# A change to a kernel

A Trainium2 kernel in raw Bass. Each change is traced through the code before it is run; then its result is given, and at the end why.

## The inputs

From the reference program:

~~~python
kernel_name = 'mk_flamingo_gated_d4_seqx_r4_b9c0dd'
~~~

The reference program's inputs, by name, type and shape:

~~~text
x: float32 [4, 1024, 256]
ctx_768: float32 [4, 77, 192]
mask_BxS2_bk0: bool [4, 77]
g_xattn: float32 [4]
g_ffn: float32 [4]
L0_xattn_ln_x_g: float32 [192]
L0_xattn_ln_x_b: float32 [192]
L0_xattn_ln_l_g: float32 [256]
L0_xattn_ln_l_b: float32 [256]
L0_xattn_qn_g: float32 [64]
L0_xattn_kn_g: float32 [64]
L0_xattn_Wq: float32 [256, 256]
L0_xattn_Wkv: float32 [512, 192]
L0_xattn_Wlkv: float32 [512, 256]
L0_xattn_Wo: float32 [256, 256]
L0_xattn_bo: float32 [256]
L0_ffn_router_w: float32 [256, 8]
L0_ffn_router_b: float32 [8]
L0_ffn_expert_w: float32 [8, 256, 256]
L0_ffn_expert_b: float32 [8, 256]
L1_xattn_Wq: float32 [256, 256]
L1_xattn_bq: float32 [256]
L1_xattn_Wk: float32 [192, 256]
L1_xattn_bk: float32 [256]
L1_xattn_Wv: float32 [192, 256]
L1_xattn_bv: float32 [256]
L1_xattn_Wo: float32 [256, 256]
L1_xattn_bo: float32 [256]
L1_ffn_gate_w: float32 [256, 8]
L1_ffn_w1: float32 [8, 256, 128]
L1_ffn_w2: float32 [8, 128, 256]
L1_ffn_w3: float32 [8, 256, 128]
L2_xattn_Wq: float32 [256, 1024]
L2_xattn_Wkv: float32 [192, 2048]
L2_xattn_Wproj: float32 [1024, 256]
L2_xattn_bproj: float32 [256]
L2_ffn_kernel: float32 [256, 256]
L2_ffn_bias: float32 [256]
L2_ffn_a: float32 [256, 16]
L2_ffn_b: float32 [16, 256]
L3_xattn_Wq: float32 [256, 256]
L3_xattn_bq: float32 [256]
L3_xattn_Wk: float32 [192, 256]
L3_xattn_bk: float32 [256]
L3_xattn_Wv: float32 [192, 256]
L3_xattn_bv: float32 [256]
L3_xattn_W1: float32 [256, 512]
L3_xattn_b1: float32 [512]
L3_xattn_W2: float32 [512, 256]
L3_xattn_b2: float32 [256]
L3_ffn_router_w: float32 [8, 256]
L3_ffn_w1: float32 [8, 256, 1024]
L3_ffn_b1: float32 [8, 1024]
L3_ffn_w2: float32 [8, 1024, 256]
L3_ffn_b2: float32 [8, 256]
~~~

## The kernel

This version passes the check below. Parts that the changes do not touch are left out, as marked.

~~~python
from contextlib import ExitStack, contextmanager
import concourse.bass as bass
from concourse import mybir
F32 = mybir.dt.float32
BF16 = mybir.dt.bfloat16
U8 = mybir.dt.uint8
U32 = mybir.dt.uint32
ALU = mybir.AluOpType
ACT = mybir.ActivationFunctionType
AX = mybir.AxisListType
P = 128
B, S, D = 4, 1024, 256
T = S // P
DK = D // P
BLK = 512
NB = S // BLK
TB = BLK // P
M = 77
C = 192
C1 = C - P
E = 8
# ... lines 22 to 34 left out
EPS = 1e-5
# ... lines 36 to 44 left out
def flamingo_kernel(nc, a, out, upto=8):
    ctx = ExitStack()
    with ctx:
        named = []
        def sb(name, shape, dt=F32, stack=ctx):
            named.append(name)
            name = name if stack is ctx else f"{name}_{len(named)}"
            return stack.enter_context(nc.sbuf_tensor(name, shape, dt))
        def sem(name):
            return ctx.enter_context(nc.semaphore(name))
        psum = ctx.enter_context(nc.psum_tensor("psum", [P, 8 * 512], F32))
        def bank(i, n=512):
            return psum[:, 512 * i:512 * i + n]
# ... lines 58 to 70 left out
                def _(sp):
                    sp.sem_clear(range(old[0].num, old[-1].num + 1))
# ... lines 73 to 76 left out
        ident = sb("ident", [P, P])
# ... lines 78 to 82 left out
        tg = sb("tg", [P, 8])
        neg_half = sb("neg_half", [P, 16])
# ... lines 85 to 95 left out
        xn = sb("xn", [P, T, D])
        xT = sb("xT", [P, DK, S])
# ... lines 98 to 110 left out
        e0_b = wsb("e0_b", [E, D])
        w1_q = wsb("w1_q", [P, DK, D])
        w1_k = wsb("w1_k", [P, 2, D])
        w1_v = wsb("w1_v", [P, 2, D])
# ... lines 115 to 124 left out
        w3_q = wsb("w3_q", [P, DK, D])
        w3_k = wsb("w3_k", [P, 2, D])
        w3_v = wsb("w3_v", [P, 2, D])
# ... lines 128 to 130 left out
        def col(name, k=0):
            return cols[:, COLS[name] + k:COLS[name] + k + 1]
        def row(name):
            return rows[:, ROWS[name] * D:(ROWS[name] + 1) * D]
# ... lines 135 to 215 left out
            def _(act):
                loaded(act, "cols")
                act.activation(tg[:, :], cols[:, COLS["gates"]:COLS["gates"] + 8], ACT.Tanh).then_inc(tanhed, 1)
# ... lines 219 to 244 left out
        def tiles_of(c):
            return range(c * TB, (c + 1) * TB)
        def tok(t):
# ... lines 248 to 308 stand in the diff
                    loaded(pe, group)
                    def turn_tile(t):
                        if t >= 2:
                            pe.wait_ge(evac, per * (t - 1))
                        for k in range(chunks):
# ... lines 314 to 321 stand in the diff
                            pe.wait_ge(updated, t - 1)
                        for k in range(chunks):
# ... lines 324 to 332 stand in the diff
                        for i in range(per):
                            n = min(4, chunks - 4 * i)
# ... lines 335 to 348 stand in the diff
                    for t in range(T):
# ... lines 350 to 364 stand in the diff
        def probs(n):
            return xn[:, 2 * (n % NPT):2 * (n % NPT) + 2, :].rearrange("p t d -> p (t d)")
        def load_stage(b):
            with stage("load", 11) as (block, (xs, cs, ms, stated, added, powed, normed, masked, turned,
# ... lines 369 to 407 left out
                def _(pool):
                    pool.wait_ge(stated, 2)
                    pool.tensor_scalar(rs[:, 0:1], mv[:, 1:2], EPS, None, ALU.add).then_inc(added, 1)
                    pool.wait_ge(added, 1)
                    pool.tensor_tensor(rs[:, 1:2], rs[:, 0:1], neg_half[0:M, 0:1], ALU.pow).then_inc(powed, 1)
                @block.tensor
                def _(pe):
                    pe.wait_ge(cs, 16)
                    pe.transpose(bank(0, M), c_tok[:, 0:P], ident[0:M, 0:M])
                    pe.transpose(bank(1, M)[0:C1, :], c_tok[:, P:C], ident[0:M, 0:M]).then_inc(turned, 1)
                    pe.wait_ge(normed, 1)
                    pe.transpose(bank(2, M), c_nrm[:, 0:P], ident[0:M, 0:M])
                    pe.transpose(bank(3, M)[0:C1, :], c_nrm[:, P:C], ident[0:M, 0:M]).then_inc(turned, 1)
                @block.scalar
                def _(act):
# ... lines 423 to 426 left out
                    act.activation(cnT[:, 0, :], bank(2, M), ACT.Identity, bias=col("ln_x_b", 0),
                                   scale=col("ln_x_g", 0)).then_inc(evac, 1)
                    act.activation(cnT[0:C1, 1, :], bank(3, M)[0:C1, :], ACT.Identity,
                                   bias=col("ln_x_b", 1)[0:C1, :], scale=col("ln_x_g", 1)[0:C1, :]).then_inc(evac, 1)
        NK0 = T + 1
        KEYS0 = S + M
# ... lines 433 to 440 stand in the diff
                fl = sb("fl", [P, NK0, 2 * H0], stack=tmp)
                ri = sb("ri", [P, NK0, 2 * H0], stack=tmp)
# ... lines 443 to 551 left out
                def _(pool):
# ... lines 553 to 555 left out
                    for j in range(NK0):
                        n = key_rows(j)
                        h = 0 if j < T else H0
                        pool.wait_ge(summed, j + 1)
                        pool.tensor_scalar(fl[0:n, j, h:], ss[0:n, j, h:], 1.0 / DH0, 1e-16, ALU.mult,
                                           ALU.max).then_inc(floored, 1)
# ... lines 562 to 567 stand in the diff
                mx = sb("mx", [P, 2, TB], stack=tmp)
# ... lines 569 to 684 left out
        def chained(dve, step):
            count = [0]
            def chain(op):
                count[0] += 1
                op.then_inc(step, 1)
                dve.wait_ge(step, count[0])
# ... lines 691 to 698 stand in the diff
                wt = sb("wt", [P, T, E], stack=tmp)
                s1 = sb("s1", [P, 5, T], stack=tmp)
                wT = sb("wT", [E, T, P], stack=tmp)
                PAIRS = E // 2
                NBK = 5
                @block.tensor
                def _(pe):
                    loaded(pe, "e0")
                    for t in range(T):
                        for k in range(DK):
# ... lines 709 to 714 stand in the diff
                            if n >= NBK:
                                pe.wait_ge(added, 2 * (n - NBK + 1))
                            for k in range(DK):
# ... lines 718 to 735 stand in the diff
                    act.activation(ex[:, :, :], lg[:, :, :], ACT.Exp).then_inc(exped, 1)
                    act.wait_ge(turned, 1)
                    act.activation(wT[:, 0:TB, :], bank(5)[0:E, :].rearrange("p (t q) -> p t q", q=P),
# ... lines 739 to 744 stand in the diff
                    total, inverse, best, order, gate = (s1[:, i, :] for i in range(5))
                    dve.wait_ge(logged, 1)
# ... lines 747 to 759 left out
                    for t in range(T):
                        for e in range(E):
                            n = t * E + e
                            dve.wait_ge(mm_done, n // 2 + 1)
                            if e:
                                dve.wait_ge(added, n)
# ... lines 766 to 778 stand in the diff
                one2 = sb("one2", [P, T, E], stack=tmp)
                wt = sb("wt", [P, T, E], stack=tmp)
# ... lines 781 to 787 left out
                def _(pe):
# ... lines 789 to 809 left out
                    def down_pair(n):
# ... lines 811 to 817 left out
                        mm.then_inc(down, 1)
                    for n in range(N + 3):
                        if n < N:
                            up(n)
                        if 2 <= n < N + 2:
# ... lines 823 to 828 stand in the diff
                    act.activation(ex[:, :, :], lg[:, :, :], ACT.Exp).then_inc(exped, 1)
                    act.wait_ge(weighted, 1)
                    def evacuate(n):
                        act.wait_ge(turned, n + 1)
# ... lines 833 to 836 left out
                    for n in range(N + 2):
                        if n < N:
                            t, p = divmod(n, PAIRS)
                            act.wait_ge(up_done, n + 1)
                            if n >= 2:
                                act.wait_ge(gated_h, n - 1)
                            for i in range(2):
                                e = 2 * p + i
                                act.activation(sl[:, n % 2, i, :], bank(n % 3)[:, i * D:i * D + P], ACT.Silu,
# ... lines 846 to 851 stand in the diff
                    total, inverse, best, order, gate = (s1[:, i, :] for i in range(5))
                    dve.wait_ge(logged, 1)
                    chain(dve.tensor_copy(lg[:, :, :], bank(7, T * E).rearrange("p (t e) -> p t e", e=E)))
                    chain(dve.tensor_reduce(total, lg[:, :, :], AX.X, ALU.max))
                    dve.tensor_tensor(lg[:, :, :], lg[:, :, :], over(total), ALU.subtract).then_inc(centred, 1)
# ... lines 857 to 865 left out
                    dve.tensor_tensor(wt[:, :, :], one1[:, :, :], over(inverse), ALU.mult).then_inc(weighted, 1)
                    dve.wait_ge(weighted, 1)
                    def update(t):
# ... lines 869 to 874 stand in the diff
                        if n >= 2:
                            dve.wait_ge(turned, n - 1)
# ... lines 877 to 882 left out
                        op.then_inc(gated_h, 1)
                        if n >= PAIRS + 2 and n % PAIRS == 2:
# ... lines 885 to 892 stand in the diff
                    loaded(pe, group)
                    for g in range(G):
                        for kc, r in enumerate((P, C1 + 1)):
# ... lines 896 to 914 left out
                def _(act):
                    for i in range(G * NB):
                        g, c = divmod(i, NB)
                        act.wait_ge(q_done, i + 1)
                        act.activation(qT[:, g, blk(c)], bank(i % 2), ACT.Identity,
                                       bias=col(bq, g)).then_inc(q_evac, 1)
# ... lines 921 to 942 left out
                def _(pool):
                    for g in range(G):
                        pool.tensor_copy(vbig[:, :, g, DH1::DH1 + 1], head_of_row[:, :, :])
                    for i in range(G * NB):
# ... lines 947 to 952 stand in the diff
                HALF = GM // 2
# ... lines 954 to 986 left out
                def _(act):
                    for c in range(NB):
                        act.wait_ge(turned, c + 1)
                        act.activation(shift[:, blk(c)], bank(6 + c)[0:H1, :], ACT.Copy,
                                       scale=-1.0).then_inc(shifted, 1)
# ... lines 992 to 1056 left out
        def clipped_attend_stage(name, qT, kbd, vbig, shift, o_tok):
            with stage(name, 7) as (block, (sdone, clipped, shifted, edone, pv, recd, ok)), ExitStack() as tmp:
# ... lines 1059 to 1108 left out
                def _(dve):
# ... lines 1110 to 1129 left out
                    for n in range(total):
# ... lines 1131 to 1138 left out
                        if n >= len(CH) + 3 and (n - 3) % len(CH) == 0:
                            normalise((n - 3) // len(CH) - 1)
                    subtract(total - 1)
# ... lines 1142 to 1148 stand in the diff
                    for j in range(KC2):
                        for kc, r in enumerate((P, C1)):
                            mm = pe.matmul(bank(j // 4)[:, (j % 4) * M:(j % 4 + 1) * M], w2_kv[0:r, kc, tok(j)],
                                           ctxT[0:r, kc, :], start=(kc == 0), stop=(kc == 1))
                    mm.then_inc(k_done, 1)
# ... lines 1154 to 1160 left out
                def _(act):
                    act.wait_ge(k_done, 1)
                    for i in range(2):
                        for p in range(2):
                            r = slice(DH2 * p, DH2 * (p + 1))
                            act.activation(kT[r, 8 * i + p:8 * i + 8:2, :],
                                           bank(i, 4 * M)[r, :].rearrange("p (j m) -> p j m", m=M),
                                           ACT.Copy).then_inc(k_evac, 1)
# ... lines 1169 to 1178 left out
                def _(pool):
                    pool.memset(v_aug[:, :, :], 1.0).then_inc(cleared, 1)
                    pool.memset(xn[:, :, :], 0.0).then_inc(cleared, 1)
                    pool.wait_ge(cleared, 2)
                    pool.wait_ge(k_evac, 4)
                    for p in range(2):
# ... lines 1185 to 1194 stand in the diff
                oT = sb("oT2", [P, 2, KC2, P], stack=tmp)
                mx = sb("mx", [P, TB, 2], stack=tmp)
# ... lines 1197 to 1201 left out
                def _(pe):
# ... lines 1203 to 1283 left out
                    for u in range(UNITS):
# ... lines 1285 to 1292 left out
                            queries(u + 2)
                        if u + 1 < UNITS:
# ... lines 1295 to 1300 stand in the diff
                        act.wait_ge(q_done, u + 1)
                        if u >= 3:
                            act.wait_ge(sdone, 2 * (u - 2))
                            act.wait_ge(q_bf, u - 2)
# ... lines 1305 to 1320 left out
                    for u in range(UNITS):
# ... lines 1322 to 1330 left out
                        if u + 2 < UNITS:
                            queries(u + 2)
# ... lines 1333 to 1338 stand in the diff
                        pool.wait_ge(q_evac, u + 1)
# ... lines 1340 to 1345 stand in the diff
                        for i in range(2):
                            dve.wait_ge(scored, 2 * u + i + 1)
                            if u:
                                dve.wait_ge(turned, u)
# ... lines 1350 to 1369 left out
                    def update(c):
                        high_half(c * TB)
                        for t in tiles_of(c):
                            if t % TB + 1 < TB:
                                high_half(t + 1)
# ... lines 1375 to 1380 stand in the diff
                            largest(u + 1)
                        if u and u % KC2 == 0:
                            update(u // KC2 - 1)
                        outputs(u, 0)
# ... lines 1385 to 1391 stand in the diff
                    loaded(pe, "lora")
                    for c in range(NB):
# ... lines 1394 to 1397 left out
                    for t in range(T):
                        if t >= 4:
                            pe.wait_ge(updated, t - 3)
                        for k in range(DK):
                            pe.matmul(bank(2 + t % 4, D), xT[:, k, tok(t)], wq8[:, k, :], start=(k == 0), stop=False)
# ... lines 1403 to 1421 stand in the diff
                @block.tensor
                def _(pe):
# ... lines 1424 to 1429 left out
                    for c in range(NB):
# ... lines 1431 to 1440 left out
                        for t in tiles_of(c):
                            if t >= 2:
                                pe.wait_ge(updated, t - 1)
                            for m in range(HC):
# ... lines 1445 to 1450 stand in the diff
                        for k in range(DK):
                            act.wait_ge(turned, DK * c + k + 1)
                            act.activation(oT[:, k, blk(c)], bank(DK * c + k), ACT.Copy).then_inc(evac, 1)
                    for c in range(NB):
                        if c:
                            act.wait_ge(summed, TB * c)
                        for m in range(HC):
                            n = c * HC + m
# ... lines 1459 to 1470 stand in the diff
                lg = sb("lg", [P, T, E], stack=tmp)
                ex = sb("ex", [P, T, E], stack=tmp)
                onehot = sb("onehot", [P, T, E], stack=tmp)
                before = sb("before", [P, T + 1, E], stack=tmp)
# ... lines 1475 to 1478 left out
                def _(sp):
                    sp.dma_start(residual.rearrange("(b t p) d -> b p t d", p=P, t=T)[bass.ds(b, 1)]
                                 .rearrange("o p t d -> p (o t) d"), x[:, :, :]).then_inc(saved, 16)
                    sp.wait_ge(saved, 16)
# ... lines 1483 to 1495 left out
                def _(act):
                    act.wait_ge(centred, 1)
                    act.activation(ex[:, :, :], lg[:, :, :], ACT.Exp).then_inc(exped, 1)
# ... lines 1499 to 1536 left out
                def _(pool):
                    pool.wait_ge(placed, 1)
                    for t in range(T):
                        pool.indirect_dma_start(out=slots_in, out_offset=bass.IndirectOffsetOnAxis(
                            ap=to[:, t:t + 1], axis=0), in_=xn[:, t, :], in_offset=None,
                            bounds_check=SLOTS - 1, oob_is_err=False).then_inc(sent, 16)
                    pool.wait_ge(sent, b * (16 * T) + 16 * T)
# ... lines 1544 to 1591 left out
                def _(act):
                    for n in range(2 * FC):
                        half, f = divmod(n, FC)
                        act.wait_ge(up_done, n + 1)
                        act.activation(hT[:, f, half * HALF:(half + 1) * HALF], bank(4 + n % 2, HALF), ACT.Gelu,
                                       bias=b1[:, f:f + 1]).then_inc(gelued, 1)
# ... lines 1598 to 1623 left out
                def _(sp):
                    sp.dma_start(x[:, :, :], residual.rearrange(of_batch, p=P, t=T)[bass.ds(b, 1)]
                                 .rearrange("o p t d -> p (o t) d")).then_inc(xs, 16)
                    sp.wait_ge(summed, T)
                    sp.dma_start(out.rearrange(of_batch, p=P, t=T)[bass.ds(b, 1)]
                                 .rearrange("o p t d -> p (o t) d"), x[:, :, :]).then_inc(stored, 16)
                    sp.wait_ge(stored, 16)
# ... lines 1631 to 1641 left out
                def _(pool):
                    pool.wait_ge(indexed, 1)
                    for t in range(T):
                        pool.indirect_dma_start(out=got[:, t, :], out_offset=None, in_=slots_out,
                                                in_offset=bass.IndirectOffsetOnAxis(ap=idx[:, t:t + 1], axis=0),
                                                bounds_check=SLOTS - 1, oob_is_err=True).then_inc(fetched[t], 16)
        def small_buffers(stack):
            return (sb("qT1", [P, G, S], stack=stack), sb("qTb1", [P, G, S], BF16, stack=stack),
                    sb("kbd", [P, G, GM], stack=stack), sb("kbdb", [P, G, GM], BF16, stack=stack),
                    sb("vbig", [P, len(CH), G, VW], stack=stack), sb("shift1", [H1, S], BF16, stack=stack))
# ... lines 1652 to 1658 stand in the diff
                qTb = sb("qTb0", [P, DK, S], BF16, stack=tmp)
                kTb = sb("kTb0", [P, DK, KEYS0 + 3], BF16, stack=tmp)
                v_aug = sb("v0", [P, NK0, H0, 2 * DH0], stack=tmp)
                qkv0_stage(qT, kT, qTb, kTb, v_aug)
# ... lines 1663 to 1683 stand in the diff
                    v_aug = sb("v2", [P, H2, DH2 + 1], stack=tmp)
# ... lines 1685 to 1702 stand in the diff
                    @block.sync
                    def _(sp):
                        sp.dma_start(out.rearrange("(b t p) d -> b p t d", p=P, t=T)[bass.ds(b, 1)]
                                     .rearrange("o p t d -> p (o t) d"), x[:, :, :]).then_inc(dumped, 16)
                        sp.wait_ge(dumped, 16)
                        for group in loads:
                            loaded(sp, group)
# ... lines 1710 to 1720 left out
                    def _(sp):
                        expert_loads(sp, 0, bufs[0], loading)
                        sp.wait_ge(loading, 16 * 5)
# ... lines 1724 to 1773 left out
~~~

## The check

Each version is built for the chip and then run in the instruction-level simulator with its race detector on. The run must end, and the outputs must be finite and agree with the reference within bounds. A version can fail by a data race, a semaphore race, a deadlock, NaN or inf, wrong values, a read of memory that it has not written, or a refusal by the build. The simulator fills memory that was never written with NaN and refuses most reads of bytes that still belong to an earlier tile.

## Change 1, to the kernel above

~~~diff
--- before.py
+++ after.py
@@ -248,61 +248,115 @@
             return slice(t * P, (t + 1) * P)
         def blk(c):
             return slice(c * BLK, (c + 1) * BLK)
-        def norm_stage(name, bias_row=None, double=False):
-            with stage(name, 10) as (block, (stated, varied, added, powed, normed, turned, evac,
-                                             biased, s2, s3)), ExitStack() as tmp:
+        NORM_SEMS = 7
+        class Norm:
+            def __init__(self, sems, stack):
+                self.stated, self.varied, self.added, self.powed, self.normed, self.turned, self.evac = sems
+                self.st = sb("st", [P, T, 6], stack=stack)
+                self.mv = sb("mv", [P, T, 2], stack=stack)
+                self.rs = sb("rs", [P, 2, T], stack=stack)
+            def vector(self, dve, t):
+                dve.bn_stats(self.st[:, t, :], x[:, t, :]).then_inc(self.stated, 1)
+                if t:
+                    self.aggregate(dve, t - 1)
+                if t == TB:
+                    self.normalise(dve, 0)
+                if t == T - 1:
+                    self.aggregate(dve, t)
+                    self.normalise(dve, 1)
+            def aggregate(self, dve, t):
+                dve.wait_ge(self.stated, t + 1)
+                dve.bn_aggr(self.mv[:, t, :], self.st[:, t, :]).then_inc(self.varied, 1)
+            def normalise(self, dve, c):
+                dve.wait_ge(self.powed, c + 1)
+                for t in tiles_of(c):
+                    dve.tensor_scalar(xn[:, t, :], x[:, t, :], self.mv[:, t, 0:1], self.rs[:, 1, t:t + 1],
+                                      ALU.subtract, ALU.mult).then_inc(self.normed, 1)
+            def gpsimd(self, pool):
+                for c in range(NB):
+                    ts = slice(c * TB, (c + 1) * TB)
+                    pool.wait_ge(self.varied, TB * (c + 1))
+                    pool.tensor_scalar(self.rs[:, 0, ts], self.mv[:, ts, 1], EPS, None, ALU.add).then_inc(self.added, 1)
+                    pool.wait_ge(self.added, c + 1)
+                    pool.tensor_tensor(self.rs[:, 1, ts], self.rs[:, 0, ts], neg_half[:, ts],
+                                       ALU.pow).then_inc(self.powed, 1)
+            def tensor(self, pe):
+                for c in range(NB):
+                    for t in tiles_of(c):
+                        pe.wait_ge(self.normed, t + 1)
+                        for k in range(DK):
+                            pe.transpose(bank(DK * c + k)[:, tok(t % TB)], xn[:, t, tok(k)],
+                                         ident[:, :]).then_inc(self.turned, 1)
+            def scalar(self, act):
+                for c in range(NB):
+                    act.wait_ge(self.turned, DK * TB * (c + 1))
+                    for k in range(DK):
+                        act.activation(xT[:, k, blk(c)], bank(DK * c + k), ACT.Copy).then_inc(self.evac, 1)
+        def add_bias(pool, name, biased):
+            for t in range(T):
+                pool.tensor_tensor(x[:, t, :], x[:, t, :], row(name), ALU.add).then_inc(biased, 1)
+        def first_norm_stage():
+            with stage("norm0", 7) as (block, (stated, varied, added, powed, normed, turned, evac)), \
+                    ExitStack() as tmp:
                 st = sb("st", [P, T, 6], stack=tmp)
                 mv = sb("mv", [P, T, 2], stack=tmp)
                 rs = sb("rs", [P, 2, T], stack=tmp)
-                rounds = 2 if double else 1
+                ROUNDS = 2 * NB
                 @block.vector
                 def _(dve):
-                    for r in range(rounds):
+                    def stats(n):
+                        r, c = divmod(n, NB)
                         src = x if r == 0 else xn
                         if r:
-                            dve.wait_ge(normed, T * r)
-                        for t in range(T):
+                            dve.wait_ge(normed, TB * (n - NB + 1))
+                        for i, t in enumerate(tiles_of(c)):
                             dve.bn_stats(st[:, t, :], src[:, t, :]).then_inc(stated, 1)
-                        for t in range(T):
-                            dve.wait_ge(stated, T * r + t + 1)
+                        for i, t in enumerate(tiles_of(c)):
+                            dve.wait_ge(stated, TB * n + i + 1)
                             dve.bn_aggr(mv[:, t, :], st[:, t, :]).then_inc(varied, 1)
-                        dve.wait_ge(powed, r + 1)
-                        for t in range(T):
+                    def normalise(n):
+                        r, c = divmod(n, NB)
+                        src = x if r == 0 else xn
+                        dve.wait_ge(powed, n + 1)
+                        for t in tiles_of(c):
                             dve.tensor_scalar(xn[:, t, :], src[:, t, :], mv[:, t, 0:1], rs[:, 1, t:t + 1],
                                               ALU.subtract, ALU.mult).then_inc(normed, 1)
+                    stats(0)
+                    stats(1)
+                    normalise(0)
+                    stats(2)
+                    normalise(1)
+                    stats(3)
+                    normalise(2)
+                    normalise(3)
                 @block.gpsimd
                 def _(pool):
-                    for r in range(rounds):
-                        pool.wait_ge(varied, T * (r + 1))
-                        pool.tensor_scalar(rs[:, 0, :], mv[:, :, 1], EPS, None, ALU.add).then_inc(added, 1)
-                        pool.wait_ge(added, r + 1)
-                        pool.tensor_tensor(rs[:, 1, :], rs[:, 0, :], neg_half[:, 0:T], ALU.pow).then_inc(powed, 1)
-                    if bias_row is not None:
-                        pool.wait_ge(normed, T)
-                        for t in range(T):
-                            pool.tensor_tensor(x[:, t, :], x[:, t, :], row(bias_row),
-                                               ALU.add).then_inc(biased, 1)
+                    for n in range(ROUNDS):
+                        c = n % NB
+                        ts = slice(c * TB, (c + 1) * TB)
+                        pool.wait_ge(varied, TB * (n + 1))
+                        pool.tensor_scalar(rs[:, 0, ts], mv[:, ts, 1], EPS, None, ALU.add).then_inc(added, 1)
+                        pool.wait_ge(added, n + 1)
+                        pool.tensor_tensor(rs[:, 1, ts], rs[:, 0, ts], neg_half[:, ts], ALU.pow).then_inc(powed, 1)
                 @block.tensor
                 def _(pe):
-                    for c in range(NB):
-                        for t in tiles_of(c):
-                            pe.wait_ge(normed, T * (rounds - 1) + t + 1)
-                            for k in range(DK):
-                                pe.transpose(bank(DK * c + k)[:, tok(t % TB)], xn[:, t, tok(k)],
-                                             ident[:, :]).then_inc(turned, 1)
+                    for t in range(T):
+                        pe.wait_ge(normed, T + t + 1)
+                        for k in range(DK):
+                            pe.transpose(bank(DK * (t // TB) + k)[:, tok(t % TB)], xn[:, t, tok(k)],
+                                         ident[:, :]).then_inc(turned, 1)
                 @block.scalar
                 def _(act):
                     for c in range(NB):
                         act.wait_ge(turned, DK * TB * (c + 1))
                         for k in range(DK):
-                            if double:
-                                act.activation(xT[:, k, blk(c)], bank(DK * c + k), ACT.Identity,
-                                               bias=col("ln_l_b", k), scale=col("ln_l_g", k)).then_inc(evac, 1)
-                            else:
-                                act.activation(xT[:, k, blk(c)], bank(DK * c + k), ACT.Copy).then_inc(evac, 1)
-        def project_stage(name, o_tok, w, group, chunks, gate, c0=0, count=T):
-            with stage(name, 4) as (block, (turned, evac, summed, updated)), ExitStack() as tmp:
+                            act.activation(xT[:, k, blk(c)], bank(DK * c + k), ACT.Identity,
+                                           bias=col("ln_l_b", k), scale=col("ln_l_g", k)).then_inc(evac, 1)
+        def project_stage(name, o_tok, w, group, chunks, gate):
+            with stage(name, 4 + NORM_SEMS) as (block, (turned, evac, summed, updated, *sems)), \
+                    ExitStack() as tmp:
                 oT = sb("oT", [P, 2, chunks, P], stack=tmp)
+                norm = Norm(sems, tmp)
                 per = (chunks + 3) // 4
                 @block.tensor
                 def _(pe):
@@ -314,8 +368,8 @@
                             pe.transpose(bank(per * (t % 2) + k // 4)[:, tok(k % 4)], o_tok[:, t, tok(k)],
                                          ident[:, :]).then_inc(turned, 1)
                     turn_tile(0)
-                    for t in range(count):
-                        if t + 1 < count:
+                    for t in range(T):
+                        if t + 1 < T:
                             turn_tile(t + 1)
                         pe.wait_ge(evac, per * (t + 1))
                         if t >= 2:
@@ -324,9 +378,10 @@
                             mm = pe.matmul(bank(6 + t % 2, D), oT[:, t % 2, k, :], w[:, k, :],
                                            start=(k == 0), stop=(k == chunks - 1))
                         mm.then_inc(summed, 1)
+                    norm.tensor(pe)
                 @block.scalar
                 def _(act):
-                    for t in range(count):
+                    for t in range(T):
                         act.wait_ge(turned, chunks * (t + 1))
                         if t >= 2:
                             act.wait_ge(summed, t - 1)
@@ -335,14 +390,21 @@
                             act.activation(oT[:, t % 2, 4 * i:4 * i + n, :],
                                            bank(per * (t % 2) + i, n * P).rearrange("p (k q) -> p k q", q=P),
                                            ACT.Copy).then_inc(evac, 1)
+                    norm.scalar(act)
                 @block.vector
                 def _(dve):
-                    for t in range(count):
+                    for t in range(T):
                         dve.wait_ge(summed, t + 1)
-                        dve.scalar_tensor_tensor(out=x[:, c0 + t, :], in0=bank(6 + t % 2, D), scalar=tg[:, gate:gate + 1],
-                                                 in1=x[:, c0 + t, :], op0=ALU.mult, op1=ALU.add).then_inc(updated, 1)
+                        dve.scalar_tensor_tensor(out=x[:, t, :], in0=bank(6 + t % 2, D), scalar=tg[:, gate:gate + 1],
+                                                 in1=x[:, t, :], op0=ALU.mult, op1=ALU.add).then_inc(updated, 1)
+                        dve.wait_ge(updated, t + 1)
+                        norm.vector(dve, t)
+                @block.gpsimd
+                def _(pool):
+                    norm.gpsimd(pool)
         def project_T_stage(name, oT, w, group, chunks, gate):
-            with stage(name, 2) as (block, (summed, updated)):
+            with stage(name, 2 + NORM_SEMS) as (block, (summed, updated, *sems)), ExitStack() as tmp:
+                norm = Norm(sems, tmp)
                 @block.tensor
                 def _(pe):
                     loaded(pe, group)
@@ -350,15 +412,24 @@
                         if t >= 4:
                             pe.wait_ge(updated, t - 3)
                         for k in range(chunks):
-                            mm = pe.matmul(bank(t % 4, D), oT[:, k, tok(t)], w[:, k, :],
+                            mm = pe.matmul(bank(4 + t % 4, D), oT[:, k, tok(t)], w[:, k, :],
                                            start=(k == 0), stop=(k == chunks - 1))
                         mm.then_inc(summed, 1)
+                    norm.tensor(pe)
+                @block.scalar
+                def _(act):
+                    norm.scalar(act)
+                @block.gpsimd
+                def _(pool):
+                    norm.gpsimd(pool)
                 @block.vector
                 def _(dve):
                     for t in range(T):
                         dve.wait_ge(summed, t + 1)
-                        dve.scalar_tensor_tensor(out=x[:, t, :], in0=bank(t % 4, D), scalar=tg[:, gate:gate + 1],
+                        dve.scalar_tensor_tensor(out=x[:, t, :], in0=bank(4 + t % 4, D), scalar=tg[:, gate:gate + 1],
                                                  in1=x[:, t, :], op0=ALU.mult, op1=ALU.add).then_inc(updated, 1)
+                        dve.wait_ge(updated, t + 1)
+                        norm.vector(dve, t)
         def halves(h):
             return (slice(64 * (h % 2), 64 * (h % 2) + 64), slice(64 - 64 * (h % 2), 128 - 64 * (h % 2)))
         NPT = 4
@@ -433,8 +504,8 @@
         def key_rows(j):
             return P if j < T else M
         def qkv0_stage(qT, kT, qTb, kTb, v_aug):
-            with stage("qkv0", 11) as (block, (qk_done, v_done, squared, summed, floored, powed, normed, turned,
-                                               evac, v_evac, cleared)), ExitStack() as tmp:
+            with stage("qkv0", 12) as (block, (qk_done, v_done, squared, summed, floored, powed, normed, turned,
+                                               evac, v_evac, cleared, biased)), ExitStack() as tmp:
                 sq = xn[:, 0:4, :].rearrange("p (i z) d -> p i (z d)", i=2)
                 qk = xn[:, 4:8, :].rearrange("p (i z) d -> p i (z d)", i=2)
                 ss = sb("ss", [P, NK0, 2 * H0], stack=tmp)
@@ -562,6 +633,7 @@
                         pool.wait_ge(floored, j + 1)
                         pool.tensor_tensor(ri[0:n, j, h:], fl[0:n, j, h:], neg_half[0:n, h:2 * H0],
                                            ALU.pow).then_inc(powed, 1)
+                    add_bias(pool, "bo0", biased)
         def attend0_stage(qT, kT, qTb, kTb, v_aug, oT):
             with stage("attend0", 9) as (block, (scored, maxed, turned, shifted, sdone, edone, pv, ok,
                                                  recd)), ExitStack() as tmp:
@@ -691,8 +763,10 @@
                 return count[0]
             return chain
         def moe0_stage():
-            with stage("moe0", 10) as (block, (logged, centred, exped, step, weighted, turned, wt_ready,
-                                               mm_done, added, bias_done)), ExitStack() as tmp:
+            with stage("moe0", 11 + NORM_SEMS) as (block, (logged, centred, exped, step, weighted, turned, wt_ready,
+                                                           mm_done, added, bias_done, updated, *sems)), \
+                    ExitStack() as tmp:
+                norm = Norm(sems, tmp)
                 lg = sb("lg", [P, T, E], stack=tmp)
                 ex = sb("ex", [P, T, E], stack=tmp)
                 onehot = sb("onehot", [P, T, E], stack=tmp)
@@ -709,6 +783,18 @@
                             mm = pe.matmul(bank(6)[:, E * t:E * (t + 1)], xT[:, k, tok(t)], r0[:, k, :],
                                            start=(k == 0), stop=(k == DK - 1))
                     mm.then_inc(logged, 1)
+                    def turn_weights():
+                        pe.wait_ge(weighted, 1)
+                        for u in range(T):
+                            mm = pe.transpose(bank(5 if u < TB else 7)[0:E, tok(u % TB)], wt[:, u, :], ident[:, :])
+                        mm.then_inc(turned, 1)
+                    def bias(t):
+                        if t == 0:
+                            pe.wait_ge(wt_ready, 2)
+                        if t >= 2:
+                            pe.wait_ge(updated, t - 1)
+                        pe.matmul(bank(5 + t % 2, D), wT[:, t, :], e0_b[:, :], start=True,
+                                  stop=True).then_inc(bias_done, 1)
                     for t in range(T):
                         for p in range(PAIRS):
                             n = t * PAIRS + p
@@ -718,18 +804,13 @@
                                 mm = pe.matmul(bank(n % NBK), xT[:, k, tok(t)], e0[:, k, 512 * p:512 * (p + 1)],
                                                start=(k == 0), stop=(k == DK - 1))
                             mm.then_inc(mm_done, 1)
-                        if t == 0:
-                            pe.wait_ge(weighted, 1)
-                            for u in range(T):
-                                mm = pe.transpose(bank(5 if u < TB else 7)[0:E, tok(u % TB)], wt[:, u, :],
-                                                  ident[:, :])
-                            mm.then_inc(turned, 1)
-                    pe.wait_ge(wt_ready, 2)
-                    for t in range(T):
-                        if t >= 2:
-                            pe.wait_ge(added, 2 * T * PAIRS + t - 1)
-                        pe.matmul(bank(5 + t % 2, D), wT[:, t, :], e0_b[:, :], start=True,
-                                  stop=True).then_inc(bias_done, 1)
+                            if n == NBK - 1:
+                                turn_weights()
+                            if t and p == 1:
+                                bias(t - 1)
+                    bias(T - 1)
+                    pe.wait_ge(updated, T)
+                    norm.tensor(pe)
                 @block.scalar
                 def _(act):
                     act.wait_ge(centred, 1)
@@ -739,6 +820,10 @@
                                    ACT.Copy).then_inc(wt_ready, 1)
                     act.activation(wT[:, TB:T, :], bank(7)[0:E, :].rearrange("p (t q) -> p t q", q=P),
                                    ACT.Copy).then_inc(wt_ready, 1)
+                    norm.scalar(act)
+                @block.gpsimd
+                def _(pool):
+                    norm.gpsimd(pool)
                 @block.vector
                 def _(dve):
                     chain = chained(dve, step)
@@ -766,13 +851,16 @@
                             dve.scalar_tensor_tensor(out=x[:, t, :], in0=bank(n // 2 % NBK)[:, e % 2 * D:(e % 2 + 1) * D],
                                                      scalar=wt[:, t, e:e + 1], in1=x[:, t, :],
                                                      op0=ALU.mult, op1=ALU.add).then_inc(added, 1)
-                    dve.wait_ge(added, T * E)
-                    for t in range(T):
                         dve.wait_ge(bias_done, t + 1)
-                        dve.tensor_tensor(x[:, t, :], bank(5 + t % 2, D), x[:, t, :], ALU.add).then_inc(added, 1)
+                        dve.wait_ge(added, E * (t + 1))
+                        dve.tensor_tensor(x[:, t, :], bank(5 + t % 2, D), x[:, t, :], ALU.add).then_inc(updated, 1)
+                        dve.wait_ge(updated, t + 1)
+                        norm.vector(dve, t)
         def moe1_stage():
-            with stage("moe1", 12) as (block, (logged, centred, exped, step, weighted, up_done, silued, gated_h,
-                                               turned, evac, down, updated)), ExitStack() as tmp:
+            with stage("moe1", 12 + NORM_SEMS) as (block, (logged, centred, exped, step, weighted, up_done, silued,
+                                                           gated_h, turned, evac, down, updated, *sems)), \
+                    ExitStack() as tmp:
+                norm = Norm(sems, tmp)
                 lg = sb("lg", [P, T, E], stack=tmp)
                 ex = sb("ex", [P, T, E], stack=tmp)
                 one1 = sb("one1", [P, T, E], stack=tmp)
@@ -823,6 +911,7 @@
                             turn_pair(n - 2)
                         if n >= 3:
                             down_pair(n - 3)
+                    norm.tensor(pe)
                 @block.scalar
                 def _(act):
                     act.wait_ge(centred, 1)
@@ -846,6 +935,10 @@
                                                scale=wt[:, t, e:e + 1]).then_inc(silued, 1)
                         if n >= 2:
                             evacuate(n - 2)
+                    norm.scalar(act)
+                @block.gpsimd
+                def _(pool):
+                    norm.gpsimd(pool)
                 @block.vector
                 def _(dve):
                     chain = chained(dve, step)
@@ -869,6 +962,8 @@
                         dve.wait_ge(down, PAIRS * (t + 1))
                         dve.scalar_tensor_tensor(out=x[:, t, :], in0=bank(5 + t % 2, D), scalar=tg[:, 5:6],
                                                  in1=x[:, t, :], op0=ALU.mult, op1=ALU.add).then_inc(updated, 1)
+                        dve.wait_ge(updated, t + 1)
+                        norm.vector(dve, t)
                     for n in range(N):
                         t, p = divmod(n, PAIRS)
                         dve.wait_ge(silued, 2 * (n + 1))
@@ -885,8 +980,8 @@
                             update(t - 1)
                     update(T - 1)
         VW = HG * (DH1 + 1)
-        def small_prepare_stage(name, group, wq, wk, wv, bq, qT, qTb, kbd, kbdb, vbig):
-            with stage(name, 7) as (block, (q_done, q_evac, k_done, k_evac, v_done, v_evac, ones_done)), \
+        def small_prepare_stage(name, group, bias_row, wq, wk, wv, bq, qT, qTb, kbd, kbdb, vbig):
+            with stage(name, 7) as (block, (q_done, q_evac, k_done, k_evac, v_done, v_evac, biased)), \
                     ExitStack() as tmp:
                 @block.tensor
                 def _(pe):
@@ -947,6 +1042,7 @@
                         g, c = divmod(i, NB)
                         pool.wait_ge(q_evac, i + 1)
                         pool.tensor_copy(qTb[:, g, blk(c)], qT[:, g, blk(c)])
+                    add_bias(pool, bias_row, biased)
         def small_shift_stage(name, qTb, kbdb, shift, clip):
             with stage(name, 5) as (block, (scored, maxed, capped, turned, shifted)), ExitStack() as tmp:
                 mx = sb("mx", [P, T, H1], stack=tmp)
@@ -1142,7 +1238,7 @@
                     normalise(NB * G - 1)
         KC2 = H2 * DH2 // P
         def kv2_stage(kT, kTb, v_aug):
-            with stage("kv2", 5) as (block, (k_done, k_evac, v_done, v_evac, cleared)):
+            with stage("kv2", 6) as (block, (k_done, k_evac, v_done, v_evac, cleared, biased)):
                 @block.tensor
                 def _(pe):
                     loaded(pe, "w2")
@@ -1185,10 +1281,12 @@
                         r = slice(DH2 * p, DH2 * (p + 1))
                         pool.tensor_copy(kTb[r, :, :], kT[r, p::2, :]).then_inc(cleared, 1)
                     pool.wait_ge(cleared, 4)
+                    add_bias(pool, "bproj", biased)
         def attend2_stage(kT, kTb, v_aug):
-            with stage("attend2", 17) as (block, (q_done, q_evac, q_bf, scored, maxed, turned, shifted, sdone,
-                                                  edone, pv, recd, ok, o_turned, o_low, o_high, summed,
-                                                  updated)), ExitStack() as tmp:
+            with stage("attend2", 17 + NORM_SEMS) as (block, (
+                    q_done, q_evac, q_bf, scored, maxed, turned, shifted, sdone, edone, pv, recd, ok, o_turned,
+                    o_low, o_high, summed, updated, *sems)), ExitStack() as tmp:
+                norm = Norm(sems, tmp)
                 qT = sb("qT2", [P, 3, BLK], stack=tmp)
                 qTb = sb("qTb2", [P, 3, BLK], BF16, stack=tmp)
                 o_tok = sb("o2", [P, TB, H2 * DH2], stack=tmp)
@@ -1295,6 +1393,7 @@
                             turn_max(u + 1)
                         values(u, 1)
                     project(NB - 1)
+                    norm.tensor(pe)
                 @block.scalar
                 def _(act):
                     def queries(u):
@@ -1333,6 +1432,7 @@
                         if u + 1 < UNITS:
                             shift_rows(u + 1)
                     low_half(NB - 1)
+                    norm.scalar(act)
                 @block.gpsimd
                 def _(pool):
                     for u in range(UNITS):
@@ -1340,6 +1440,7 @@
                         if u >= 3:
                             pool.wait_ge(scored, 2 * (u - 2))
                         pool.tensor_copy(qTb[:, u % 3, :], qT[:, u % 3, :]).then_inc(q_bf, 1)
+                    norm.gpsimd(pool)
                 @block.vector
                 def _(dve):
                     def largest(u):
@@ -1375,6 +1476,8 @@
                             dve.wait_ge(summed, t + 1)
                             dve.scalar_tensor_tensor(out=x[:, t, :], in0=bank(6 + t % 2, D), scalar=tg[:, 2:3],
                                                      in1=x[:, t, :], op0=ALU.mult, op1=ALU.add).then_inc(updated, 1)
+                            dve.wait_ge(updated, t + 1)
+                            norm.vector(dve, t)
                     largest(0)
                     for u in range(UNITS):
                         if u + 1 < UNITS:
@@ -1385,7 +1488,9 @@
                         outputs(u, 1)
                     update(NB - 1)
         def lora_stage():
-            with stage("lora", 4) as (block, (a_done, a_evac, summed, updated)), ExitStack() as tmp:
+            with stage("lora", 5 + NORM_SEMS) as (block, (a_done, a_evac, summed, updated, biased, *sems)), \
+                    ExitStack() as tmp:
+                norm = Norm(sems, tmp)
                 lowT = sb("lowT", [16, NB, BLK], stack=tmp)
                 @block.tensor
                 def _(pe):
@@ -1403,19 +1508,30 @@
                         pe.wait_ge(a_evac, t // TB + 1)
                         pe.matmul(bank(2 + t % 4, D), lowT[:, t // TB, tok(t % TB)], lora_b[:, :], start=False,
                                   stop=True).then_inc(summed, 1)
+                    norm.tensor(pe)
                 @block.scalar
                 def _(act):
                     for c in range(NB):
                         act.wait_ge(a_done, c + 1)
                         act.activation(lowT[:, c, :], bank(c)[0:16, :], ACT.Copy).then_inc(a_evac, 1)
+                    norm.scalar(act)
+                @block.gpsimd
+                def _(pool):
+                    add_bias(pool, "bias2", biased)
+                    norm.gpsimd(pool)
                 @block.vector
                 def _(dve):
                     for t in range(T):
                         dve.wait_ge(summed, t + 1)
+                        dve.wait_ge(biased, t + 1)
                         dve.scalar_tensor_tensor(out=x[:, t, :], in0=bank(2 + t % 4, D), scalar=tg[:, 6:7],
                                                  in1=x[:, t, :], op0=ALU.mult, op1=ALU.add).then_inc(updated, 1)
+                        dve.wait_ge(updated, t + 1)
+                        norm.vector(dve, t)
         def mlp3_stage(o_tok):
-            with stage("mlp3", 6) as (block, (turned, evac, h_done, h_evac, summed, updated)), ExitStack() as tmp:
+            with stage("mlp3", 6 + NORM_SEMS) as (block, (turned, evac, h_done, h_evac, summed, updated, *sems)), \
+                    ExitStack() as tmp:
+                norm = Norm(sems, tmp)
                 oT = sb("oT", [P, DK, S], stack=tmp)
                 hT = sb("hT", [P, 2 * DK, BLK], stack=tmp)
                 HC = 2 * DK
@@ -1445,6 +1561,7 @@
                                 mm = pe.matmul(bank(6 + t % 2, D), hT[:, m, tok(t % TB)], w3_2[:, m, :],
                                                start=(m == 0), stop=(m == HC - 1))
                             mm.then_inc(summed, 1)
+                    norm.tensor(pe)
                 @block.scalar
                 def _(act):
                     for c in range(NB):
@@ -1459,12 +1576,18 @@
                             act.wait_ge(h_done, n + 1)
                             act.activation(hT[:, m, :], bank(4 + n % 2), ACT.Relu, bias=col("b1_3", m)
                                            ).then_inc(h_evac, 1)
+                    norm.scalar(act)
+                @block.gpsimd
+                def _(pool):
+                    norm.gpsimd(pool)
                 @block.vector
                 def _(dve):
                     for t in range(T):
                         dve.wait_ge(summed, t + 1)
                         dve.scalar_tensor_tensor(out=x[:, t, :], in0=bank(6 + t % 2, D), scalar=tg[:, 3:4],
                                                  in1=x[:, t, :], op0=ALU.mult, op1=ALU.add).then_inc(updated, 1)
+                        dve.wait_ge(updated, t + 1)
+                        norm.vector(dve, t)
         def dispatch_stage(b):
             with stage("dispatch", 9) as (block, (logged, centred, exped, step, chosen, counted, kept_x, placed,
                                                    saved)), ExitStack() as tmp:
@@ -1652,7 +1775,7 @@
         with nc.Fori(0, B) as b:
             at_start = turn[0]
             load_stage(b)
-            norm_stage("norm0", bias_row="bo0", double=True)
+            first_norm_stage()
             with ExitStack() as tmp:
                 qT = sb("qT0", [P, DK, S], stack=tmp)
                 kT = sb("kT0", [P, H0, KEYS0 + 3], stack=tmp)
@@ -1663,21 +1786,17 @@
                 attend0_stage(qT, kT, qTb, kTb, v_aug, xT)
             project_T_stage("project0", xT, w0_o, "w0", DK, 0)
             if upto > 1:
-                norm_stage("norm1")
                 moe0_stage()
             if upto > 2:
-                norm_stage("norm2", bias_row="bo1")
                 with ExitStack() as tmp:
                     small = small_buffers(tmp)
-                    small_prepare_stage("prepare1", "w1", w1_q, w1_k, w1_v, "bq1", *small[:5])
+                    small_prepare_stage("prepare1", "w1", "bo1", w1_q, w1_k, w1_v, "bq1", *small[:5])
                     small_shift_stage("shift1", small[1], small[3], small[5], True)
                     clipped_attend_stage("attend1", small[0], small[2], small[4], small[5], xn)
                 project_stage("project1", xn, w1_o, "w1", DK, 1)
             if upto > 3:
-                norm_stage("norm3")
                 moe1_stage()
             if upto > 4:
-                norm_stage("norm4", bias_row="bproj")
                 with ExitStack() as tmp:
                     kT = sb("kT2", [P, H2, M], stack=tmp)
                     kTb = sb("kTb2", [P, KC2, M], BF16, stack=tmp)
@@ -1685,18 +1804,15 @@
                     kv2_stage(kT, kTb, v_aug)
                     attend2_stage(kT, kTb, v_aug)
             if upto > 5:
-                norm_stage("norm5", bias_row="bias2")
                 lora_stage()
             if upto > 6:
-                norm_stage("norm6", bias_row="b2_3")
                 with ExitStack() as tmp:
                     small = small_buffers(tmp)
-                    small_prepare_stage("prepare3", "w3", w3_q, w3_k, w3_v, "bq3", *small[:5])
+                    small_prepare_stage("prepare3", "w3", "b2_3", w3_q, w3_k, w3_v, "bq3", *small[:5])
                     small_shift_stage("shift3", small[1], small[3], small[5], False)
                     small_attend_stage("attend3", small[0], small[2], small[4], small[5], xn)
                 mlp3_stage(xn)
             if upto > 7:
-                norm_stage("norm7")
                 dispatch_stage(b)
             else:
                 with stage("dump", 1) as (block, (dumped,)):
~~~

### Trace

1. Hunks in order.
- Norm code: `norm_stage` is replaced by a class `Norm` (7 semaphores, buffers `st`, `mv`, `rs`, PSUM banks 0-3, writes `xn` and `xT`), `add_bias`, and a half-wise `first_norm_stage`.
- `project_stage` loses `c0`/`count` and appends a norm. `project_T_stage` moves from banks 0-3 to 4-7 and appends a norm.
- `qkv0`, `small_prepare_stage` and `kv2` gain pool bias additions. `ones_done` becomes `biased`.
- `moe0` moves the weight transposes to `n == NBK - 1`, interleaves the bias matmuls, adds `updated` and a norm.
- `moe1`, `attend2`, `lora` and `mlp3` append norms; `lora` also adds its bias.
- The driver drops seven `norm_stage` calls.

2. Does `first_norm_stage` keep its counts? The vector order is stats 0, 1, normalise 0, stats 2, normalise 1, stats 3, normalise 2, 3. stats(2) waits `normed` >= 4*(2-2+1) = 4 and stats(3) waits 8, so round 1 reads finished `xn`. `stated` reaches 4, 8, 12, 16 in the order waited for. Pool's n=2 overwrites `rs[:, :, 0:4]` only after `varied` >= 12, and those increments follow the vector wait on `normed` 4, so normalise(0) has finished reading. `mv` is rewritten by stats(2) after `powed` 1 and `normed` 4. PE waits `normed` >= 9 for t=0 and 13 for t=4, both increments of round 1. `neg_half[:, ts]` is inside its 16 columns, shape [P, 4] like its partners.

3. `Norm.vector` by hand. t=0: stats only. t=1..3: stats, aggregate(t-1). t=4: stats(4), aggregate(3), which makes `varied` 4; pool gives `powed` 1, then normalise(0). t=7: aggregate(6), aggregate(7), `varied` 8, `powed` 2, normalise(1). No wait precedes its own producer. Every caller waits `updated` >= t+1 before stats read `x[:, t]`. `st` to `bn_aggr` is covered by `wait_ge(self.stated, t + 1)`, and `mv` to normalise passes through `varied` and `powed`.

4. `project_stage` has `o_tok = xn` in project1. Could normalise(0) overwrite tiles not yet transposed? It runs after `summed` >= 5, and PE issues turn_tile(0..5) before that matmul. The matmul also waited `evac` >= 5, which followed `turned`, so tiles 0-3 are read. normalise(1) follows `summed` 8. Banks: `per` = 1, so 0 and 1 are evacuated before the last matmul through `pe.wait_ge(evac, per * (t + 1))`, and 6/7 are apart from the norm's banks.

5. `project_T_stage` reads `xT` as `oT`, and `norm.scalar` writes `xT`. Its `turned` >= 8 wait needs transposes that PE issues after all eight projections. The Trainium skill's TensorE page states that matmuls start and complete in program order, so the reads are finished. Banks 4-7 and 0-3 do not meet.

6. `moe0`, possible cycle? n=4 (t=1, p=0) uses bank 4 with no `added` wait; turn_weights then waits `weighted`, which the vector engine raises before any expert product. n=5 waits `added` >= 2, then bias(0) waits `wt_ready` 2. Vector at tile 0 has raised `added` to 8 and waits `bias_done` 1, so it is released. Middle trip t=4, n=17: PE needs `added` >= 26 while vector can reach 32 before it needs bias(3); bias(3) needs `updated` 2, already given. Last: bias(7) needs `updated` 6, then tile 7 finishes.

7. `moe0` banks. Bias(0) writes bank 5 after ACT read it (`wt_ready`). Bias(1) writes bank 6 after the logits copy, which precedes `weighted`. Bias(t) waits `updated` t-1, so tile t-2, the same bank, has been read. Banks 0-4 are read by the vector engine until tile 7, and `pe.wait_ge(updated, T)` stands before `norm.tensor`. `added` now counts 8 per tile only: `wait_ge(added, E * (t + 1))` and `wait_ge(added, n)` agree with that.

8. `moe1` has no such explicit wait. Do old readers of banks 0-2 remain? The up banks are `n % 3`, read by ACT (`silued`) and then by the gating ops, whose `gated_h` precedes the turn and down pairs. The waits inside turn_pair and down_pair are left out. Independently, `norm.tensor` waits `normed` >= 1. Vector reaches normalise(0) in update(4), called from the loop at n = 22, so this alone does not cover pairs up to 31. The PE order through down_pair(31) does, provided its omitted evacuation wait exists, as its data requires.

9. `attend2`: probabilities may live in `xn`. update(0) only handles t=0..3 and never normalises. normalise(0) falls in update(1), after `outputs(u, 1)` of the last unit, so the value products have read `xn`. PE's norm transposes wait on `normed` and so follow all vector reads of banks. ACT's `low_half` must finish before the last tile's products in project(1), whose wait is left out but is needed for its operand. Pool reaches `norm.gpsimd` only after its unit loop, which does not depend on the final update.

10. `lora`: `a` uses banks 0-1, with `a_evac` 2 awaited by PE. Outputs use banks 2-5. Transposes to banks 2-3 wait `normed` >= 5, after vector has waited for `updated` 8. `biased` >= t+1 orders pool's write of `x[:, t]` before the vector update.

11. `mlp3`: ACT evacuates banks 0-3 of both halves before any hidden layer, so the transposes of `xn` come first in the order the printed side shows. h uses 4-5 and outputs 6-7. normalise(0) follows `summed` 5, in half 1, whose h needs the second half of `oT`. No overlap with unread `xn`.

12. Moved bias adds: `bo0` in `qkv0`, `bo1` in prepare1, `bproj` in `kv2`, `b2_3` in prepare3. Each comes after the norm that must see unbiased `x` and one or more stages before the next update. None of the printed lines of those stages reads `x`. Values are unchanged. Operands are SBUF fp32, legal for pool.

13. Names and counts. Unpacking: 11 names in moe0, 12 in moe1, 17 in attend2, 5 in lora, 6 in mlp3, 4 and 2 in the projections, each plus 7. `ones_done` has no increment in the printed pool code; hidden uses cannot be seen. attend2 now requests 24 semaphores where the previous maximum was 17; the stage allocator is left out. Stage count falls by seven, and `at_start` handling is left out, though the `upto` options already change that count. Buffer growth is 192+64+64 = 320 bytes per partition, small.

14. Weighing: no printed wait is missing. The riskiest new access is the norm's transposes into banks 0-3 in `moe0`, closed by `pe.wait_ge(updated, T)`; the overwrite of `xn` in project1 is closed by `dve.wait_ge(summed, t + 1)`. What remains is a build refusal from the unseen semaphore supply or a hidden wait in moe1. The forecast is a pass.

Verdict before the run: it passes the check (chance of passing: 80 in 100).

### Result

The version passed the check.

## Why change 1 passed

A near version failed with a data race:

~~~text
PsumBankConflict: PSUM bank conflict (core 0): DVE READ(psum) and the earlier PE WRITE(psum) both use PSUM bank 0, partitions 0-31, and nothing orders them: the earlier instruction is PE instruction #601 and engine DVE is only synchronized with PE instructions through #591.
Prior Instruction I-1994 :  PE Matmult wait:S[stage_0_15]>=4 out=[dt.float32@psum_set+384:[[4096, 128], [1, 128]]] in=[dt.float32@ident_set:[[128, 128], [1, 128]], dt.float32@xn_set+768:[[2048, 128], [1, 128]]] start_tensor_calc=True stop_tensor_calc=True is_transpose=True tile_size=(128, 128) tile_position=(0, 0)  update:S[stage_0_16]++1
[cut]
~~~

From that version to this one:

~~~diff
--- before.py
+++ after.py
@@ -810,4 +810,5 @@
                                 bias(t - 1)
                     bias(T - 1)
+                    pe.wait_ge(updated, T)
                     norm.tensor(pe)
                 @block.scalar
~~~

The riskiest place is the end of `moe0`. `norm.tensor(pe)` transposes into `bank(DK * c + k)`, banks 0-3, while expert products rotate through banks 0-4 and the vector engine still reads them. `normalise(0)` runs after tile 4, so `normed` reaches 4 with tiles 5-7 unread. In the near version PE's last gates were `added` >= 54 for n = 31 and `updated` >= 6 for `bias(7)`. Pairs up to 26 are then consumed, but pair 30 (tile 7, bank 0) need not be.

The message fits: `moe0` has 11 semaphores before the norm's seven, so `stage_0_15` is `normed` and `stage_0_16` is `turned`. Output +384 and `xn_set+768` name t = 3, k = 0, bank 0. The DVE instruction is cut from the message; pair 30 is the likely reader.

`pe.wait_ge(updated, T)` closes this. `updated` 8 follows `added` >= 64 and the last bias addition, after every product read. The deciding rule, that two engines must not touch one PSUM bank and quadrant unordered, is in the message and in the Trainium skill's PSUM page. The old kernel kept the norm in its own stage, reached only after `moe0`.

The trace in hindsight. Step 7 decided it, and step 14 named the same access and line.

Step 9 is false in "so follow all vector reads of banks": `normalise(0)` runs inside `update(1)` at t = 4, so `normed` reaches 4 while t = 5, 6 and 7 still have reads of banks 7, 6 and 7 to come, and `high_half` for tiles 6 and 7 still reads bank 3. The reads of banks 6 and 7 are apart from the norm's banks 0-3, and those of bank 3 are finished before the last tile's products in project(1), which wait for `o_high` and stand before `norm.tensor`, so nothing breaks.

Steps 8 and 9 rested on left-out waits, and step 13 on the left-out stage allocator. The pass settles, for the build and simulator, the 24 semaphores of `attend2` and the order in `moe1`. On a chip: not run.

To carry over. When a following stage is merged into the one before it, list the PSUM banks the moved matmuls or transposes write, and check that some wait covers the last read of each bank by the other engines. A wait on early halves, such as `normed` >= 4 here, does not cover the reads of the last tile.
